# A change to a kernel

A Trainium2 kernel in raw Bass. Each change is traced through the code before it is run; then its result is given, and at the end why.

## The inputs

From the reference program:

~~~python
kernel_name = 'mk_gnn_ffn_d4_gnn_r32_7aec33'
~~~

The reference program's inputs, by name, type and shape:

~~~text
x: float32 [3125, 256]
src: int32 [53125]
dst: int32 [53125]
edge_attr_3: float32 [53125, 3]
edge_weight: float32 [53125]
L0_gnn_W_neigh: float32 [256, 256]
L0_gnn_W_self: float32 [256, 256]
L0_gnn_b_self: float32 [256]
L0_ffn_attention_mask: float32 [8, 1, 1, 128]
L0_ffn_wr: float32 [256, 1]
L0_ffn_br: float32 [1]
L0_ffn_w1: float32 [256, 1024]
L0_ffn_b1: float32 [1024]
L0_ffn_w2: float32 [1024, 256]
L0_ffn_b2: float32 [256]
L1_gnn_W: float32 [256, 256]
L1_gnn_a_src: float32 [8, 32]
L1_gnn_a_dst: float32 [8, 32]
L1_gnn_edge_W: float32 [256, 3]
L1_gnn_edge_b: float32 [256]
L1_gnn_bias: float32 [256]
L1_ffn_gate_w: float32 [256, 8]
L1_ffn_gate_b: float32 [8]
L1_ffn_w1: float32 [8, 256, 1024]
L1_ffn_b1: float32 [8, 1024]
L1_ffn_w2: float32 [8, 1024, 256]
L1_ffn_b2: float32 [8, 256]
L2_gnn_weight_l: float32 [256, 256]
L2_gnn_bias_l: float32 [256]
L2_gnn_weight_r: float32 [256, 256]
L2_gnn_bias_r: float32 [256]
L2_ffn_gamma: float32 [256]
L2_ffn_beta: float32 [256]
L2_ffn_Wr: float32 [256, 8]
L2_ffn_br: float32 [8]
L2_ffn_W1: float32 [8, 256, 512]
L2_ffn_b1: float32 [8, 512]
L2_ffn_W2: float32 [8, 512, 256]
L2_ffn_b2: float32 [8, 256]
L3_gnn_W1: float32 [256, 128]
L3_gnn_b1: float32 [128]
L3_gnn_W2: float32 [128, 256]
L3_gnn_b2: float32 [256]
L3_ffn_W1: float32 [256, 1024]
L3_ffn_b1: float32 [1024]
L3_ffn_Wg: float32 [1024, 8]
L3_ffn_bg: float32 [8]
L3_ffn_Wd: float32 [8, 1024, 256]
L3_ffn_bd: float32 [8, 256]
~~~

## The kernel

This version passes the check below. Parts that the changes do not touch are left out, as marked.

~~~python
import concourse.bass as bass
from concourse import mybir
from concourse.bass import ds
from contextlib import ExitStack
F32, I32, U32 = mybir.dt.float32, mybir.dt.int32, mybir.dt.uint32
ALU, ACT, AX = mybir.AluOpType, mybir.ActivationFunctionType, mybir.AxisListType
P = 128
NODES, D = 3125, 256
EDGES = 53125
NT = 26
ROWS = NT * P
FULL = NODES // P
# ... lines 13 to 19 left out
LN_FIRST = 12
BF16 = mybir.dt.bfloat16
ST = 25
SRC = ST * P
BANKS = 7
REGS = 32
CELLS = BANKS * 512
TC = ET // 4
WT = CELLS // P
class Core:
    pass
def tensors(nc, g, stack):
    def sb(name, shape, dt=F32):
        return stack.enter_context(nc.sbuf_tensor(g.tag + name, shape, dt))
    g.x = sb("x_nodes", [P, NT, D])
    g.xn = sb("xn_nodes", [P, NT, D])
    g.acc = sb("edge_sums", [P, NT, D])
    g.acct = sb("edge_sums_turned", [P, 2, ROWS])
    g.deg = sb("in_degree", [P, NT])
# ... lines 39 to 42 left out
    g.ident = sb("identity", [P, P])
    g.iota = sb("iota_row", [P, 2 * P])
    g.ones = sb("ones", [P, P])
    g.node_id = sb("node_id", [P, NT])
    g.eps = sb("eps", [P, 1])
    g.stats = sb("ln_stats", [P, NT, 6])
    g.mv = sb("ln_mean_var", [P, NT, 2])
    g.rstd = sb("ln_rstd", [P, NT])
    g.first_dst = sb("first_dst", [TC, 4])
# ... lines 52 to 57 left out
    g.ps = [stack.enter_context(nc.psum_tensor(f"bank{b}", [P, 512], F32)) for b in range(8)]
def load_graph(nc, g, a):
    with ExitStack() as stack:
        sem = lambda n: nc.alloc_semaphore(g.tag + n)
        x_cleared, x_loaded, idx_loaded = sem("x_cleared"), sem("x_loaded"), sem("idx_loaded")
        consts, ident0, win = sem("consts"), sem("ident_cleared"), sem("win_ready")
        win_sum, step = sem("win_sum"), sem("window_step")
        wi = stack.enter_context(nc.sbuf_tensor(g.tag + "window_tile", [1, ET], I32))
        df = stack.enter_context(nc.sbuf_tensor(g.tag + "dst_f", [P, ET], F32))
        block = stack.enter_context(nc.Block(g.tag + "load_graph"))
# ... lines 68 to 101 left out
        def _(pe):
            pe.wait_ge(win, 1)
            pe.wait_ge(consts, 7)
            nc.tensor.matmul(g.ps[0][:, 0:ET], g.ones[0:1, :], df[0:1, :], start=True, stop=True).then_inc(win_sum, 1)
# ... lines 106 to 119 left out
def layer_norm(nc, g, table, meanwhile=None):
    with ExitStack() as stack:
        sem = lambda n: nc.alloc_semaphore(g.tag + n)
        stat, aggr, root, inv, shifted, normed, scaled, stored = (sem("ln_" + n) for n in ("stat", "aggr", "root", "inv", "shifted", "normed", "scaled", "stored"))
        shift = stack.enter_context(nc.sbuf_tensor(g.tag + "ln_shift", [P, NT], F32))
        block = stack.enter_context(nc.Block(g.tag + "layer_norm"))
        halves, BY_ACT = ((0, LN_FIRST), (LN_FIRST, NT)), LN_FIRST + 4
        @block.vector
        def _(dve):
            def statistics(lo, hi):
                for t in range(lo, hi):
                    nc.vector.bn_stats(g.stats[:, t, :], g.x[:, t, :]).then_inc(stat, 1)
                dve.wait_ge(stat, hi)
                for t in range(lo, hi):
                    nc.vector.bn_aggr(g.mv[:, t, :], g.stats[:, t, :]).then_inc(aggr, 1)
# ... lines 135 to 150 left out
            def rooted(h):
                lo, hi = halves[h]
                act.wait_ge(aggr, hi)
                nc.scalar.activation(g.rstd[:, lo:hi], g.mv[:, lo:hi, 1], ACT.Sqrt, bias=g.eps[:, 0:1]).then_inc(root, 1)
            def normalize(lo, hi):
                for t in range(lo, hi):
                    nc.scalar.activation(g.xn[:, t, :], g.x[:, t, :], ACT.Identity, bias=shift[:, t:t + 1], scale=g.rstd[:, t:t + 1]).then_inc(scaled, 1)
# ... lines 158 to 189 left out
def turn_sums(nc, g, name, chunks, den_t=None, den=None):
    with ExitStack() as stack:
        turned, back = nc.alloc_semaphore(g.tag + name + "_turned"), [nc.alloc_semaphore(g.tag + name + f"_back{k}") for k in range(2)]
        block = stack.enter_context(nc.Block(g.tag + name + "_turn_sums"))
# ... lines 194 to 222 left out
def project(nc, g, name, weights, bias, width, stage, finish, chunks=2, meanwhile=None):
    K = len(weights)
    with ExitStack() as stack:
        sem = lambda n: nc.alloc_semaphore(g.tag + name + n)
        staged = [sem(f"_staged{k}") for k in range(K)]
        turned, lhs_ready, product, used = sem("_turned"), sem("_lhs_ready"), sem("_product"), sem("_used")
        rows = stack.enter_context(nc.sbuf_tensor(g.tag + name + "_rows", [P, 2, K, chunks * P], F32))
        lhs = stack.enter_context(nc.sbuf_tensor(g.tag + name + "_lhs", [P, 2, K * chunks * P], F32))
        block = stack.enter_context(nc.Block(g.tag + name))
# ... lines 232 to 237 left out
        def _(sp):
            if meanwhile is not None:
                meanwhile(sp)
        @block.gpsimd
        def _(pool):
            if any(who == "pool" for who, f in stage):
                with nc.gpsimd.Fori(0, NT // 2) as i:
                    for s in range(2):
                        staging(pool, "pool", 2 * i + s, s)
# ... lines 247 to 306 left out
        loaded = nc.alloc_semaphore(g.tag + name + "_loaded")
        block = stack.enter_context(nc.Block(g.tag + name + "_load"))
        @block.sync
        def _(sp):
            for dst, src in pairs:
                sp.dma_start(dst, src).then_inc(loaded, 16)
            sp.wait_ge(loaded, 16 * len(pairs))
def loads(nc, g, name, pairs):
    loaded = nc.alloc_semaphore(g.tag + name + "_loaded")
    def run(sp):
        for dst, src in pairs:
# ... lines 318 to 320 left out
def rows_in(w, c=P):
    return w.rearrange("(c p) n -> p c n", p=c)
def across(v):
    return v.rearrange("(o n) -> o n", o=1).to_broadcast([P, v.shape[0]])
def layer0_gnn(nc, g, a, table):
    with ExitStack() as stack:
        sb = lambda n, s: stack.enter_context(nc.sbuf_tensor(g.tag + n, s, F32))
        w_self, w_neigh, b_self, inv = sb("w_self", [P, 2, D]), sb("w_neigh", [P, 2, D]), sb("b_self", [1, D]), sb("inv_deg", [P, NT])
# ... lines 329 to 338 left out
        sem = lambda n: nc.alloc_semaphore(g.tag + "sum_" + n)
        sb = lambda n, s, d=F32: stack.enter_context(nc.sbuf_tensor(g.tag + "sum_" + n, s, d))
# ... lines 341 to 343 left out
        cleared, negated, far, hot, summed, added, rows_in_, row_key, stored, step, numbered, last_seen, lined, spread, ones_cast = (sem(n) for n in (
            "cleared", "negated", "far", "hot", "tile_summed", "tile_added", "rows_in", "row_key", "stored", "step", "numbered", "last_seen", "lined", "spread", "ones_cast"))
        matched, counted, turned, lifted, product, used, done = (sem(n) for n in (
            "matched", "counted", "turned", "lifted", "product", "used", "done"))
        zeros = sb("zeros", [P, SRC // 2])
        edge_w, left, addends = sb("edge_w", [P, ET]), sb("edge_w_left", [P, ET]), sb("addends", [P, ET, 4], BF16)
        rows, onehot, dist = sb("rows", [P, U, D]), sb("onehot", [P, 4, P]), sb("dist", [P, 2, P])
# ... lines 351 to 356 left out
        srcf, dstf, key, own, low, low_cell, high = (sb(n, [P, ET]) for n in ("srcf", "dstf", "key", "own", "low", "low_cell", "high"))
        high_i = sb("high_i", [P, ET], I32)
        xnt = g.acc[:, :, :].rearrange("p t d -> p (t d)").rearrange("p (c n) -> p c n", c=2)
        block = stack.enter_context(nc.Block(g.tag + "sum_edges"))
        SELF = 16
        sums = lambda t: g.ps[t % 4][:, 0:D]
# ... lines 363 to 418 left out
            def turn(n):
                if n >= 1:
                    pe.wait_ge(used, n)
                for c in range(2):
                    last = nc.tensor.transpose(g.ps[5][:, c * P:(c + 1) * P], g.xn[:, n, c * P:(c + 1) * P], g.ident[:, :])
                last.then_inc(turned, 1)
# ... lines 425 to 569 left out
        product, added = nc.alloc_semaphore(g.tag + "nb_product"), nc.alloc_semaphore(g.tag + "nb_added")
        block = stack.enter_context(nc.Block(g.tag + "neighbours"))
# ... lines 572 to 580 left out
        def _(dve):
            for t in range(NT):
                dve.wait_ge(product, t + 1)
                nc.vector.scalar_tensor_tensor(out=g.x[:, t, :], in0=g.ps[t % 8][:, 0:D], scalar=inv[:, t:t + 1], in1=g.x[:, t, :],
                                               op0=ALU.mult, op1=ALU.add).then_inc(added, 1)
            dve.wait_ge(added, NT)
def turn_nodes(nc, g, xnt):
    with ExitStack() as stack:
        turned, placed = nc.alloc_semaphore(g.tag + "turn_turned"), [nc.alloc_semaphore(g.tag + f"turn_placed{k}") for k in range(2)]
        block = stack.enter_context(nc.Block(g.tag + "turn_nodes"))
        placing = lambda t: (xnt[:, :, t * P:(t + 1) * P], g.ps[t % 4][:, 0:D].rearrange("p (c n) -> p c n", c=2))
        @block.tensor
        def _(pe):
            for t in range(NT):
                if t >= 4:
                    pe.wait_ge(placed[t % 2], (t - 4) // 2 + 1)
                nc.tensor.transpose(g.ps[t % 4][:, 0:P], g.xn[:, t, 0:P], g.ident[:, :])
                nc.tensor.transpose(g.ps[t % 4][:, P:D], g.xn[:, t, P:D], g.ident[:, :]).then_inc(turned, 1)
        @block.vector
        def _(dve):
            for t in range(0, NT, 2):
                dve.wait_ge(turned, t + 1)
                nc.vector.tensor_copy(*placing(t)).then_inc(placed[0], 1)
        @block.scalar
        def _(act):
            for t in range(1, NT, 2):
                act.wait_ge(turned, t + 1)
                nc.scalar.activation(*placing(t), ACT.Copy).then_inc(placed[1], 1)
# ... lines 609 to 616 left out
        sb = lambda n, s: stack.enter_context(nc.sbuf_tensor(g.tag + n, s, F32))
        wr, br = sb("wr_rows", [P, D]), sb("br", [P, 1])
        w1, b1, w2, b2 = sb("l0_w1", [P, 2, H0]), sb("l0_b1", [P, H0 // P]), sb("l0_w2", [P, H0 // P, D]), sb("l0_b2", [1, D])
# ... lines 620 to 631 left out
            before = s2.enter_context(nc.sbuf_tensor(g.tag + "before", [P, P], F32))
# ... lines 633 to 637 left out
            def _(pool):
                nc.gpsimd.affine_select(out=before[:, :], in_=g.ones[:, :], compare_op=ALU.is_gt, fill=0.0, base=0,
                                        pattern=[[-1, P]], channel_multiplier=1).then_inc(passed, 1)
                for t in range(0, NT):
                    nc.gpsimd.tensor_tensor(g.x[:, ds(t, 1), :], g.x[:, ds(t, 1), :], g.xn[:, ds(t, 1), :], ALU.add).then_inc(passed, 1)
                place_weights(nc, g, pool, 0, PLACED[0])
            @block.sync
            def _(sp):
                sp.wait_ge(copied, 1)
                sp.dma_start(scratch.rearrange("(t p) -> t p", p=P), score_rows[:, :]).then_inc(stored, 16)
                sp.wait_ge(stored, 16)
                sp.dma_start(srow[:, :], across(scratch)).then_inc(across_in, 16)
# ... lines 650 to 743 left out
        sb = lambda n, s, d=F32: stack.enter_context(nc.sbuf_tensor(g.tag + n, s, d))
        alpha, bias = sb("alpha", [P, ET, HEADS]), sb("bias", [P, D])
        dst = g.acc[:, :, :].rearrange("p t d -> p (t d)")[:, 0:CE + 2].bitcast(I32)
# ... lines 747 to 750 left out
    parts = nc.dram_tensor("attr_parts", (3, 3 * ET * P), BF16).ap()
    w_parts = nc.dram_tensor("edge_w_parts", (3, 4, D), BF16).ap()
    with ExitStack() as stack:
        sb = lambda n, s, d=F32: stack.enter_context(nc.sbuf_tensor(g.tag + n, s, d))
        hs, w_rows = sb("h_nodes", [P, NT, AW]), sb("edge_w_rows", [ENC, D], BF16)
# ... lines 756 to 761 left out
            stat, aggr, root, inv, shifted, by_dve, by_act = (sem(n) for n in ("stat", "aggr", "root", "inv", "shifted", "normed_dve", "normed_act"))
# ... lines 763 to 848 left out
                def rooted(h):
                    lo, hi = halves[h]
                    act.wait_ge(aggr, hi)
                    nc.scalar.activation(g.rstd[:, lo:hi], g.mv[:, lo:hi, 1], ACT.Sqrt, bias=g.eps[:, 0:1]).then_inc(root, 1)
                def normalize(lo, hi):
                    for t in range(lo, hi):
                        nc.scalar.activation(g.xn[:, t, :], g.x[:, t, :], ACT.Identity, bias=shift[:, t:t + 1], scale=g.rstd[:, t:t + 1]).then_inc(by_act, 1)
                def take(t):
                    act.wait_ge(turned, t + 1)
                    if t >= 4:
                        act.wait_ge(product, t - 3)
                    nc.scalar.activation(lhs[:, t % 4, :], g.ps[t % 2][:, 0:D], ACT.Copy).then_inc(lhs_ready, 1)
# ... lines 861 to 930 left out
        sem = lambda n: nc.alloc_semaphore(g.tag + "s_" + n)
# ... lines 932 to 934 left out
        hot, looked, encoded, relued, based, mixed, reduced = (sem(n) for n in (
            "hot", "looked_up", "encoded", "relued", "based", "mixed", "reduced"))
# ... lines 937 to 945 left out
        def _(pool):
            for t in range(ET):
                if t >= U and t % Q == 0:
                    pool.wait_ge(put[t // Q % PARTS], 16 * (t // U))
                nc.gpsimd.indirect_dma_start(rows[:, t % U, :], None, htable,
                                             bass.IndirectOffsetOnAxis(ap=g.srcc[:, t:t + 1].bitcast(U32), axis=0)).then_inc(gathered[t % U], 16)
# ... lines 952 to 997 left out
        def _(act):
            for t in range(ET):
                act.wait_ge(encoded, t + 1)
                if t >= 4:
                    act.wait_ge(mixed, t - 3)
                nc.scalar.activation(enc[:, t % 4, :], g.ps[t % 4][:, 0:D], ACT.Relu).then_inc(relued, 1)
# ... lines 1004 to 1059 left out
        def _(pool):
            nc.gpsimd.iota(dist[:, :], [[-1, P]], base=0, channel_multiplier=1).then_inc(diff, 1)
            place_weights(nc, g, pool, PLACED[0], PLACED[1])
# ... lines 1063 to 1199 left out
        def _(pool):
            nc.gpsimd.memset(no_edges[:, :], 0.0).then_inc(blank, 1)
            for t in range(ST):
                nc.gpsimd.tensor_tensor(g.x[:, t, :], g.x[:, t, :], bias[:, :], ALU.add).then_inc(biased, 1)
            place_weights(nc, g, pool, PLACED[1], ET)
# ... lines 1205 to 1294 left out
        def _(sp):
            sp.dma_start(table.rearrange("(t p) d -> p t d", p=P), src[:, :, :]).then_inc(table_stored, 16)
            sp.wait_ge(table_stored, 16)
# ... lines 1298 to 1464 left out
        def _(sp):
            for c, (lo, hi) in enumerate(chunks):
                for k in range(picks):
                    sp.dma_start(held[k][:, lo:hi, :], r.back[k * ROWS + lo * P:k * ROWS + hi * P, :].rearrange("(t p) d -> p t d", p=P)).then_inc(back_in[c], 16)
# ... lines 1469 to 1579 left out
            def normalize(lo, hi):
                for t in range(lo, hi):
                    nc.scalar.activation(out[:, t, :], g.x[:, t, :], ACT.Identity, bias=shift[:, t:t + 1], scale=scale2[:, t:t + 1]).then_inc(scaled, 1)
# ... lines 1583 to 1657 left out
def layer1_ffn(nc, g, a, table):
    with ExitStack() as stack:
# ... lines 1660 to 1668 left out
        with ExitStack() as s2:
            sem = lambda n: nc.alloc_semaphore(g.tag + "e_" + n)
            sb2 = lambda n, s: s2.enter_context(nc.sbuf_tensor(g.tag + "e_" + n, s, F32))
# ... lines 1672 to 1679 left out
            rows, xt, ht, y = sb2("rows", [P, 2, NR, D]), sb2("xt", [P, 2, SLOTS]), sb2("ht", [P, NF, SLOTS]), sb2("y", [P, 2, NR, D])
# ... lines 1681 to 1782 left out
            def _(pool):
                def take(e):
                    for n in range(NR):
                        take_rows(nc, r, table, rows[:, e % 2, n, :], e * NR + n).then_inc(taken[e % 2], 16)
# ... lines 1787 to 1803 left out
def layer2_ffn(nc, g, a, table):
    with ExitStack() as stack:
        sb = lambda n, s, d=F32: stack.enter_context(nc.sbuf_tensor(g.tag + n, s, d))
        r = new_route(nc, g, stack, "mo", 2, T2 * P)
        NC = H2 // P
        w1, w2 = sb("w1", [P, 2, E * H2]), sb("w2", [P, NC, E * D])
        flat = g.xn[:, :, :].rearrange("p t d -> p (t d)")
        b1, b2 = flat[:, 0:E * H2], flat[:, E * H2:E * (H2 + D)]
# ... lines 1812 to 1814 left out
        with ExitStack() as s2:
            sb2 = lambda n, s: s2.enter_context(nc.sbuf_tensor(g.tag + n, s, F32))
            gamma, beta, wr, br, logits = sb2("gamma", [P, D]), sb2("beta", [P, D]), sb2("wr", [P, 2, E]), sb2("br", [1, E]), sb2("logits", [P, NT, E])
            g_cols, b_cols = sb2("gamma_cols", [P, 2]), sb2("beta_cols", [P, 2])
            ready = nc.alloc_semaphore(g.tag + "mo_weights_loaded")
# ... lines 1820 to 1828 left out
        with ExitStack() as s2:
            sem = lambda n: nc.alloc_semaphore(g.tag + "e_" + n)
            IN, OUT = 8, 4
            loaded = [sem(f"loaded{s}") for s in range(IN)]
            stored = [sem(f"stored{s}") for s in range(OUT)]
            turned, xt_ready, hidden, biased, active, turned_h, ht_ready, product, copied = (sem(n) for n in (
                "turned", "xt_ready", "hidden", "biased", "active", "turned_h", "ht_ready", "product", "copied"))
            part = lambda k, lo, m, n: g.acct[:, k, lo:lo + m * n].rearrange("p (s n) -> p s n", s=m)
            rows, xt, h, ht, y = part(0, 0, IN, D), part(0, IN * D, 2, D), part(1, 0, 2, H2), part(1, 2 * H2, 2, H2), part(1, 4 * H2, OUT, D)
# ... lines 1838 to 1851 left out
            def _(pe):
                own = [nc.tensor.alloc_register(g.tag + f"owner{s}") for s in range(2)]
# ... lines 1854 to 1919 left out
            def _(dve):
                own = [nc.vector.alloc_register(g.tag + f"dve_owner{s}") for s in range(2)]
# ... lines 1922 to 1959 left out
def layer3_ffn(nc, g, a, table):
    NF = H3 // P
    with ExitStack() as stack:
        sb = lambda n, s, d=F32: stack.enter_context(nc.sbuf_tensor(g.tag + n, s, d))
        r = new_route(nc, g, stack, "top", 1, T3 * P)
        w1, b1, wd, bd = sb("w1", [P, 2, H3]), sb("b1", [P, NF]), sb("wd", [P, NF, E * D]), g.acc[:, :, :].rearrange("p t d -> p (t d)")[:, 0:E * D]
        with ExitStack() as s1:
# ... lines 1967 to 1970 left out
            with ExitStack() as s2:
                sem = lambda n: nc.alloc_semaphore(g.tag + "g_" + n)
                xnt = g.acct
                ht = s2.enter_context(nc.sbuf_tensor(g.tag + "g_ht", [P, NF, 2 * P], F32))
# ... lines 1975 to 1977 left out
                G = 2 * P
# ... lines 1979 to 1984 left out
                def _(pool):
                    nc.gpsimd.memset(zeros[:, :], 0.0).then_inc(blank, 1)
# ... lines 1987 to 2029 left out
        with ExitStack() as s2:
            sem = lambda n: nc.alloc_semaphore(g.tag + "e_" + n)
            sb2 = lambda n, s: s2.enter_context(nc.sbuf_tensor(g.tag + "e_" + n, s, F32))
            IN, OUT = 8, 4
            loaded, stored = [sem(f"loaded{s}") for s in range(IN)], [sem(f"stored{s}") for s in range(OUT)]
# ... lines 2035 to 2037 left out
            rows, y = g.acct[:, 0, 0:IN * D].rearrange("p (s d) -> p s d", d=D), g.acct[:, 1, 0:OUT * D].rearrange("p (s d) -> p s d", d=D)
            block = s2.enter_context(nc.Block(g.tag + "experts"))
            @block.tensor
            def _(pe):
                own = [nc.tensor.alloc_register(g.tag + f"owner{s}") for s in range(2)]
# ... lines 2043 to 2099 left out
            def _(dve):
                own = [nc.vector.alloc_register(g.tag + f"dve_owner{s}") for s in range(2)]
# ... lines 2102 to 2123 left out
def weighted_products(nc, g, a, table, bias):
    S, half, w = 6, SRC // 2, SRC // 8
    whole = NODES // P
    with ExitStack() as stack:
        sem = lambda n: nc.alloc_semaphore(g.tag + "b_" + n)
        sb = lambda n, s, d=F32: stack.enter_context(nc.sbuf_tensor(g.tag + "b_" + n, s, d))
        loaded = [sem(f"loaded{k}") for k in range(S)]
        stored, listed, fetched, used, done, lifted, numbered, biased = (sem(n) for n in (
# ... lines 2132 to 2136 left out
        rest = NODES - whole * P
        order = [(h, s) for h in range(2) for s in range(WT)]
        @block.sync
        def _(sp):
# ... lines 2141 to 2149 left out
            for i, (h, s) in enumerate(order):
                if i >= S:
                    sp.wait_ge(used, i - S + 1)
                sp.dma_start(weights[:, i % S, :], by_row[s * P:(s + 1) * P, h * half:(h + 1) * half]).then_inc(loaded[i % S], 16)
        @block.gpsimd
        def _(pool):
            nc.gpsimd.memset(idx[:, :, :], 0).then_inc(numbered, 1)
            pool.wait_ge(numbered, 1)
            nc.gpsimd.iota(idx[0:rest, 0, :], [[0, 2]], base=whole * P, channel_multiplier=1).then_inc(numbered, 1)
            pool.wait_ge(stored, 16)
            pool.wait_ge(listed, 16 * (WT - whole))
# ... lines 2161 to 2165 left out
        def _(pe):
            for i, (h, s) in enumerate(order):
                pe.wait_ge(loaded[i % S], 16 * (i // S + 1))
                if i == whole:
                    pe.wait_ge(fetched, 16 * (WT - whole))
                for c in range(2):
                    rows = g.xn[:, s, c * P:(c + 1) * P] if s < whole else extra[:, s - whole, c * P:(c + 1) * P]
# ... lines 2173 to 2180 left out
        def _(act):
            for h in range(2):
                for b in range(8):
# ... lines 2184 to 2187 left out
                    at = h * half + b % 4 * w
                    nc.scalar.activation(g.acct[:, b // 4, at:at + w], g.ps[b][:, 0:w], ACT.Copy).then_inc(lifted, 1)
        @block.vector
        def _(dve):
            nc.vector.tensor_tensor(bias[:, 0, :], bias[:, 0, :], bias[:, 1, :], ALU.add).then_inc(biased, 1)
            dve.wait_ge(biased, 1)
            nc.vector.tensor_tensor(g.x[:, 0:ST, :], g.x[:, 0:ST, :], bias[:, 0, :].unsqueeze(1).to_broadcast([P, ST, D]), ALU.add).then_inc(biased, 1)
            dve.wait_ge(biased, 2)
def layer2_sums(nc, g, wl, wr):
    with ExitStack() as stack:
        turned, placed, product, added = (nc.alloc_semaphore(g.tag + "o_" + n) for n in ("turned", "placed", "product", "added"))
# ... lines 2199 to 2202 left out
        def _(pe):
            def turn(t):
# ... lines 2205 to 2211 left out
            for t in range(ST):
                if t + AHEAD < ST:
                    turn(t + AHEAD)
                if t >= 4:
                    pe.wait_ge(added, t - 3)
                bank = g.ps[4 + t % 4][:, 0:D]
                for c in range(2):
                    nc.tensor.matmul(bank, g.acct[:, c, t * P:(t + 1) * P], wl[:, c, :], start=(c == 0), stop=False)
                pe.wait_ge(placed, t + 1)
                for c in range(2):
                    last = nc.tensor.matmul(bank, xnt[:, t % 4, c, :], wr[:, c, :], start=False, stop=(c == 1))
                last.then_inc(product, 1)
        @block.scalar
        def _(act):
            for t in range(ST):
                act.wait_ge(turned, t + 1)
                if t >= 4:
                    act.wait_ge(product, t - 3)
                nc.scalar.activation(xnt[:, t % 4, :, :], g.ps[t % 4][:, 0:D].rearrange("p (c n) -> p c n", c=2), ACT.Copy).then_inc(placed, 1)
        @block.vector
        def _(dve):
            for t in range(ST):
                dve.wait_ge(product, t + 1)
                nc.vector.tensor_tensor(g.x[:, t, :], g.x[:, t, :], g.ps[4 + t % 4][:, 0:D], ALU.add).then_inc(added, 1)
            dve.wait_ge(added, ST)
def layer2_gnn(nc, g, a, table):
    with ExitStack() as stack:
        sb = lambda n, s: stack.enter_context(nc.sbuf_tensor(g.tag + n, s, F32))
        wl, wr, bias = sb("wl", [P, 2, D]), sb("wr", [P, 2, D]), sb("bias", [P, 2, D])
        layer_norm(nc, g, None, loads(nc, g, "l2g", [(wl[:, :, :], rows_in(a.l2g_w_l)), (wr[:, :, :], rows_in(a.l2g_w_r)),
                                    (bias[:, 0, :], a.l2g_b_l.to_broadcast([P, D])), (bias[:, 1, :], a.l2g_b_r.to_broadcast([P, D]))]))
# ... lines 2243 to 2272 stand in the diff
        sb = lambda n, s, d=F32: stack.enter_context(nc.sbuf_tensor(g.tag + name + n, s, d))
        loaded = [sem(f"_loaded{k}") for k in range(S)]
        used, lifted, turned, cut, left, done, out_ready = (sem(n) for n in (
# ... lines 2276 to 2286 stand in the diff
                if s >= S:
                    sp.wait_ge(used, s - S + 1)
# ... lines 2289 to 2312 stand in the diff
                else:
                    pe.wait_ge(left, 2)
                for b in range(BANKS):
                    for c in range(4):
                        last = nc.tensor.matmul(g.ps[b][:, 0:width(b)], extra_parts[:, k, c * C3:(c + 1) * C3], owners[:, c, b * 512:b * 512 + width(b)],
                                                start=(b == BANKS - 1 and k == 0 and c == 0), stop=(k == 2 and c == 3))
                    if k == 2:
                        last.then_inc(done, 1)
# ... lines 2321 to 2326 stand in the diff
            act.wait_ge(turned, 1)
            nc.scalar.activation(extra_parts[:, 0, :], g.ps[7][0:TC, :], ACT.Copy).then_inc(cut, 1)
            act.wait_ge(left, 1)
            nc.scalar.activation(extra_parts[:, 1, :], extra_rest[:, :], ACT.Copy).then_inc(cut, 1)
            for b in range(0, BANKS - 1, 2):
                act.wait_ge(done, b + 1)
# ... lines 2333 to 2344 stand in the diff
            dve.wait_ge(cut, 2)
            nc.vector.tensor_tensor(extra_parts[:, 2, :], extra_rest[:, :], extra_parts[:, 1, :], ALU.subtract).then_inc(left, 1)
            for b in range(1, BANKS - 1, 2):
                dve.wait_ge(done, b + 1)
# ... lines 2349 to 2432 stand in the diff
            @block.tensor
            def _(pe):
                for t in range(ST):
                    if t >= 8:
                        pe.wait_ge(placed, t - 7)
                    nc.tensor.matmul(g.ps[t % 8][:, 0:D], out[:, t * P:(t + 1) * P], w2[:, :], start=True, stop=True).then_inc(product, 1)
            @block.vector
            def _(dve):
                for t in range(ST):
                    dve.wait_ge(product, t + 1)
                    nc.vector.scalar_tensor_tensor(out=g.x[:, t, :], in0=g.ps[t % 8][:, 0:D], scalar=dinv[:, t:t + 1], in1=g.x[:, t, :],
                                                   op0=ALU.mult, op1=ALU.add).then_inc(placed, 1)
                dve.wait_ge(placed, ST)
def store_out(nc, g, src, out):
    with ExitStack() as stack:
        stored = nc.alloc_semaphore("out_stored")
        block = stack.enter_context(nc.Block("store_out"))
        @block.sync
        def _(sp):
            sp.dma_start(out[0:FULL * P, :].rearrange("(t p) d -> p t d", p=P), src[:, 0:FULL, :]).then_inc(stored, 16)
            sp.dma_start(out[FULL * P:NODES, :], src[0:REST, FULL, :]).then_inc(stored, 16)
            sp.wait_ge(stored, 32)
def build(nc, a, out, stages):
    g = Core()
    g.tag = ""
    with ExitStack() as stack:
        tensors(nc, g, stack)
        table = nc.dram_tensor("xn_rows", (ROWS, D), F32).ap()
        load_graph(nc, g, a)
        for s in stages:
            g.tag = s.__name__ + "_"
# ... lines 2464 to 2515 left out
~~~

## The check

Each version is built for the chip and then run in the instruction-level simulator with its race detector on. The run must end, and the outputs must be finite and agree with the reference within bounds. A version can fail by a data race, a semaphore race, a deadlock, NaN or inf, wrong values, a read of memory that it has not written, or a refusal by the build. The simulator fills memory that was never written with NaN and refuses most reads of bytes that still belong to an earlier tile.

## Change 1, to the kernel above

~~~diff
--- before.py
+++ after.py
@@ -2243,30 +2243,230 @@
         weighted_products(nc, g, a, table, bias)
         layer2_sums(nc, g, wl, wr)
 C3 = 128
-def split_rows(nc, g, name, rows, parts):
-    with ExitStack() as stack:
-        cut, left = nc.alloc_semaphore(g.tag + name + "_cut"), nc.alloc_semaphore(g.tag + name + "_left")
-        rest = stack.enter_context(nc.sbuf_tensor(g.tag + name + "_rest", [P, ST // 5, 5 * C3], F32))
-        block = stack.enter_context(nc.Block(g.tag + name))
-        N, n = ST // 5, 5 * C3
-        at = lambda k, c: parts[:, k, c * n:(c + 1) * n]
-        @block.scalar
-        def _(act):
-            for c in range(N):
-                nc.scalar.activation(at(0, c), rows[:, c * n:(c + 1) * n], ACT.Copy).then_inc(cut, 1)
-            for c in range(N):
-                act.wait_ge(left, c + 1)
-                nc.scalar.activation(at(1, c), rest[:, c, :], ACT.Copy).then_inc(cut, 1)
-        @block.vector
-        def _(dve):
-            for c in range(N):
-                dve.wait_ge(cut, c + 1)
-                nc.vector.tensor_tensor(rest[:, c, :], rows[:, c * n:(c + 1) * n], at(0, c), ALU.subtract).then_inc(left, 1)
-            for c in range(N):
-                dve.wait_ge(cut, N + c + 1)
-                nc.vector.tensor_tensor(at(2, c), rest[:, c, :], at(1, c), ALU.subtract).then_inc(left, 1)
-            dve.wait_ge(left, 2 * N)
-def count_products(nc, g, name, parts, owners, out, own=None, ready=None, before=None, beside=None):
+def cut_high(nc, parts, values, lo, hi):
+    return nc.scalar.activation(parts[:, 0, lo:hi], values[:, lo:hi], ACT.Copy)
+def cut_middle(nc, parts, rest, lo, hi):
+    return nc.scalar.activation(parts[:, 1, lo:hi], rest, ACT.Copy)
+def leave_rest(nc, parts, values, rest, lo, hi):
+    return nc.vector.tensor_tensor(rest, values[:, lo:hi], parts[:, 0, lo:hi], ALU.subtract)
+def cut_low(nc, parts, rest, lo, hi):
+    return nc.vector.tensor_tensor(parts[:, 2, lo:hi], rest, parts[:, 1, lo:hi], ALU.subtract)
+class Front:
+    def __init__(self, nc, g, a, stack, k):
+        sem = lambda n: nc.alloc_semaphore(g.tag + "front_" + n)
+        sb = lambda n, s, d=F32: stack.enter_context(nc.sbuf_tensor(g.tag + "front_" + n, s, d))
+        self.nc, self.g, self.a, self.k = nc, g, a, k
+        (self.loaded, self.stat, self.aggr, self.root, self.inv, self.shifted, self.by_act, self.by_dve, self.turned, self.lhs_ready, self.product,
+         self.evicted, self.high, self.middle, self.rested, self.low, self.listed, self.rooted, self.degrees, self.own_ready, self.owned, self.offset, self.biased) = (sem(n) for n in (
+            "loaded", "stat", "aggr", "root", "inv", "shifted", "by_act", "by_dve", "turned", "lhs_ready", "product",
+            "evicted", "high", "middle", "rested", "low", "listed", "rooted", "degrees", "own_ready", "owned", "offset", "biased"))
+        self.lhs, self.rest = (v.rearrange("p (s d) -> p s d", s=n) for v, n in ((k.out[:, 0:4 * D], 4), (k.out[:, 4 * D:4 * D + 10 * C3], 2)))
+        self.shift_ln = sb("ln_shift", [P, NT])
+        self.halves, self.BY_ACT = ((0, LN_FIRST), (LN_FIRST, ST)), LN_FIRST + 4
+        self.chunks = [(5 * c * C3, 5 * (c + 1) * C3) for c in range(ST // 5)]
+        self.owners_ready, self.owners_count = self.owned, 4
+    def sync(self, sp):
+        k, a = self.k, self.a
+        for dst, src in ((k.w1[:, :, :], rows_in(a.l3g_w1)), (k.w2[:, :], a.l3g_w2), (k.b1[:, :], across(a.l3g_b1)), (k.b2[:, :], a.l3g_b2.to_broadcast([P, D]))):
+            sp.dma_start(dst, src).then_inc(self.loaded, 16)
+    def gpsimd(self, pool):
+        nc, g, k = self.nc, self.g, self.k
+        nc.gpsimd.iota(k.nodes, [[1, SRC]], base=0, channel_multiplier=0, allow_small_or_imprecise_dtypes=True).then_inc(self.listed, 1)
+        pool.wait_ge(self.loaded, 64)
+        pool.wait_ge(self.by_act, self.BY_ACT)
+        pool.wait_ge(self.by_dve, ST - self.BY_ACT)
+        for t in range(ST):
+            nc.gpsimd.tensor_tensor(g.x[:, t, :], g.x[:, t, :], k.b2[:, :], ALU.add).then_inc(self.biased, 1)
+        pool.wait_ge(self.biased, ST)
+    def tensor(self, pe):
+        nc, g = self.nc, self.g
+        def turn(t):
+            if t < self.BY_ACT:
+                pe.wait_ge(self.by_act, t + 1)
+            else:
+                pe.wait_ge(self.by_dve, t - self.BY_ACT + 1)
+            if t >= 2:
+                pe.wait_ge(self.lhs_ready, t - 1)
+            for c in range(2):
+                last = nc.tensor.transpose(g.ps[t % 2][:, c * P:(c + 1) * P], g.xn[:, t, c * P:(c + 1) * P], g.ident[:, :])
+            last.then_inc(self.turned, 1)
+        def multiply(t):
+            if t == 0:
+                pe.wait_ge(self.loaded, 64)
+            if t >= 3:
+                pe.wait_ge(self.evicted, t - 2)
+            pe.wait_ge(self.lhs_ready, t + 1)
+            for c in range(2):
+                last = nc.tensor.matmul(g.ps[2 + t % 3][:, 0:C3], self.lhs[:, t % 4, c * P:(c + 1) * P], self.k.w1[:, c, :], start=(c == 0), stop=(c == 1))
+            last.then_inc(self.product, 1)
+        turn(0)
+        for t in range(ST):
+            if t + 1 < ST:
+                turn(t + 1)
+            multiply(t)
+        pe.wait_ge(self.evicted, ST)
+    def parts_ready(self, pe, s):
+        if s % 5 == 0:
+            pe.wait_ge(self.low, s // 5 + 1)
+    def scalar(self, act):
+        nc, g = self.nc, self.g
+        def rooted(h):
+            lo, hi = self.halves[h]
+            act.wait_ge(self.aggr, hi)
+            nc.scalar.activation(g.rstd[:, lo:hi], g.mv[:, lo:hi, 1], ACT.Sqrt, bias=g.eps[:, 0:1]).then_inc(self.root, 1)
+        def normalize(lo, hi):
+            for t in range(lo, hi):
+                nc.scalar.activation(g.xn[:, t, :], g.x[:, t, :], ACT.Identity, bias=self.shift_ln[:, t:t + 1], scale=g.rstd[:, t:t + 1]).then_inc(self.by_act, 1)
+        def take(t):
+            act.wait_ge(self.turned, t + 1)
+            if t >= 4:
+                act.wait_ge(self.product, t - 3)
+            nc.scalar.activation(self.lhs[:, t % 4, :], g.ps[t % 2][:, 0:D], ACT.Copy).then_inc(self.lhs_ready, 1)
+        def high(c):
+            act.wait_ge(self.evicted, 5 * c + 5)
+            cut_high(nc, self.k.parts, self.k.hs, *self.chunks[c]).then_inc(self.high, 1)
+        def middle(c):
+            act.wait_ge(self.rested, c + 1)
+            cut_middle(nc, self.k.parts, self.rest[:, c % 2, :], *self.chunks[c]).then_inc(self.middle, 1)
+        nc.scalar.activation(self.k.dinv[:, :], g.deg[:, :], ACT.Sqrt, bias=g.ones[:, 0:1]).then_inc(self.rooted, 1)
+        rooted(0)
+        act.wait_ge(self.shifted, 1)
+        normalize(0, 4)
+        for t in range(4):
+            normalize(t + 4, t + 5)
+            take(t)
+        normalize(8, LN_FIRST)
+        rooted(1)
+        act.wait_ge(self.shifted, 2)
+        normalize(LN_FIRST, self.BY_ACT)
+        for t in range(4, ST):
+            take(t)
+            if t >= 7 and t % 5 == 2:
+                high(t // 5 - 1)
+            if t >= 9 and t % 5 == 4:
+                middle(t // 5 - 1)
+        high(ST // 5 - 1)
+        middle(ST // 5 - 1)
+    def vector(self, dve):
+        nc, g, k = self.nc, self.g, self.k
+        def statistics(lo, hi):
+            for t in range(lo, hi):
+                nc.vector.bn_stats(g.stats[:, t, :], g.x[:, t, :]).then_inc(self.stat, 1)
+            dve.wait_ge(self.stat, hi)
+            for t in range(lo, hi):
+                nc.vector.bn_aggr(g.mv[:, t, :], g.stats[:, t, :]).then_inc(self.aggr, 1)
+        def invert(h):
+            lo, hi = self.halves[h]
+            dve.wait_ge(self.root, h + 1)
+            nc.vector.reciprocal(g.rstd[:, lo:hi], g.rstd[:, lo:hi]).then_inc(self.inv, 1)
+            dve.wait_ge(self.inv, h + 1)
+            nc.vector.scalar_tensor_tensor(out=self.shift_ln[:, lo:hi], in0=g.mv[:, lo:hi, 0], scalar=-1.0, in1=g.rstd[:, lo:hi],
+                                           op0=ALU.mult, op1=ALU.mult).then_inc(self.shifted, 1)
+        def rest(c):
+            if c >= 2:
+                dve.wait_ge(self.low, c - 1)
+            dve.wait_ge(self.high, c + 1)
+            leave_rest(nc, k.parts, k.hs, self.rest[:, c % 2, :], *self.chunks[c]).then_inc(self.rested, 1)
+        def low(c):
+            dve.wait_ge(self.middle, c + 1)
+            cut_low(nc, k.parts, self.rest[:, c % 2, :], *self.chunks[c]).then_inc(self.low, 1)
+        statistics(0, LN_FIRST)
+        invert(0)
+        dve.wait_ge(self.rooted, 1)
+        nc.vector.reciprocal(k.dinv[:, :], k.dinv[:, :]).then_inc(self.degrees, 1)
+        statistics(LN_FIRST, ST)
+        invert(1)
+        for t in range(self.BY_ACT, ST):
+            nc.vector.tensor_scalar(g.xn[:, t, :], g.x[:, t, :], g.mv[:, t, 0:1], g.rstd[:, t:t + 1],
+                                    ALU.subtract, ALU.mult).then_inc(self.by_dve, 1)
+        dve.wait_ge(self.degrees, 1)
+        nc.vector.tensor_tensor(k.dinv2[:, :], k.dinv[:, :], k.dinv[:, :], ALU.mult).then_inc(self.degrees, 1)
+        nc.vector.tensor_copy(k.own[:, :], g.ident[:, :]).then_inc(self.own_ready, 1)
+        for t in range(ST):
+            dve.wait_ge(self.product, t + 1)
+            nc.vector.tensor_scalar(k.hs[:, t * C3:(t + 1) * C3], g.ps[2 + t % 3][:, 0:C3], k.dinv[:, t:t + 1], None, ALU.mult).then_inc(self.evicted, 1)
+            if t >= 8 and t % 5 == 3:
+                rest(t // 5 - 1)
+            if t >= 11 and t % 5 == 1:
+                low(t // 5 - 2)
+        low(ST // 5 - 2)
+        rest(ST // 5 - 1)
+        low(ST // 5 - 1)
+        dve.wait_ge(self.listed, 1)
+        for c in range(4):
+            nc.vector.tensor_scalar(k.owners[:, c, :], k.nodes[0:TC, :], g.first_dst[:, c:c + 1], None, ALU.is_equal).then_inc(self.owned, 1)
+        dve.wait_ge(self.loaded, 64)
+        nc.vector.tensor_tensor(k.shift.rearrange("p (t d) -> p t d", d=C3), k.b1[:, :].unsqueeze(1).to_broadcast([P, ST, C3]),
+                                k.dinv[:, 0:ST].unsqueeze(2).to_broadcast([P, ST, C3]), ALU.mult).then_inc(self.offset, 1)
+        dve.wait_ge(self.own_ready, 1)
+        dve.wait_ge(self.degrees, 2)
+        dve.wait_ge(self.offset, 1)
+class Middle:
+    def __init__(self, nc, g, stack, k):
+        sem = lambda n: nc.alloc_semaphore(g.tag + "mid_" + n)
+        self.nc, self.g, self.k = nc, g, k
+        self.turned, self.added, self.scaled, self.shifted, self.relued, self.high, self.rested, self.middle, self.low = (sem(n) for n in (
+            "turned", "added", "scaled", "shifted", "relued", "high", "rested", "middle", "low"))
+        self.rest = k.out[:, 0:8 * C3].rearrange("p (s d) -> p s d", s=2)
+        self.span = lambda b: (4 * b * C3, min(4 * b + 4, ST) * C3)
+        self.owners_ready, self.owners_count = None, 0
+    def sync(self, sp):
+        pass
+    def gpsimd(self, pool):
+        pass
+    def tensor(self, pe):
+        nc, g = self.nc, self.g
+        for t in range(ST):
+            last = nc.tensor.transpose(g.ps[t // 4][:, t % 4 * P:(t % 4 + 1) * P], self.k.out[:, t * P:(t + 1) * P], g.ident[:, :])
+            if t % 4 == 3 or t == ST - 1:
+                last.then_inc(self.turned, 1)
+        pe.wait_ge(self.added, BANKS)
+    def parts_ready(self, pe, s):
+        if s % 4 == 0:
+            pe.wait_ge(self.low, s // 4 + 1)
+    def scalar(self, act):
+        nc, hs, parts = self.nc, self.k.hs, self.k.parts
+        def relu(b):
+            lo, hi = self.span(b)
+            act.wait_ge(self.shifted, b + 1)
+            nc.scalar.activation(hs[:, lo:hi], hs[:, lo:hi], ACT.Relu).then_inc(self.relued, 1)
+            act.wait_ge(self.relued, b + 1)
+            cut_high(nc, parts, hs, lo, hi).then_inc(self.high, 1)
+        def middle(b):
+            lo, hi = self.span(b)
+            act.wait_ge(self.rested, b + 1)
+            cut_middle(nc, parts, self.rest[:, b % 2, 0:hi - lo], lo, hi).then_inc(self.middle, 1)
+        relu(0)
+        for b in range(BANKS):
+            middle(b)
+            if b + 1 < BANKS:
+                relu(b + 1)
+    def vector(self, dve):
+        nc, g, hs, parts = self.nc, self.g, self.k.hs, self.k.parts
+        for b in range(BANKS):
+            lo, hi = self.span(b)
+            dve.wait_ge(self.turned, b + 1)
+            nc.vector.tensor_tensor(hs[:, lo:hi], hs[:, lo:hi], g.ps[b][:, 0:hi - lo], ALU.add).then_inc(self.added, 1)
+        def shift(b):
+            lo, hi = self.span(b)
+            n, v = (hi - lo) // C3, hs[:, lo:hi].rearrange("p (t d) -> p t d", d=C3)
+            dve.wait_ge(self.added, b + 1)
+            nc.vector.tensor_tensor(v, v, self.k.dinv2[:, 4 * b:4 * b + n].unsqueeze(2).to_broadcast([P, n, C3]), ALU.mult).then_inc(self.scaled, 1)
+            dve.wait_ge(self.scaled, b + 1)
+            nc.vector.tensor_tensor(hs[:, lo:hi], hs[:, lo:hi], self.k.shift[:, lo:hi], ALU.add).then_inc(self.shifted, 1)
+        shift(0)
+        for b in range(BANKS):
+            lo, hi = self.span(b)
+            r = self.rest[:, b % 2, 0:hi - lo]
+            if b >= 2:
+                dve.wait_ge(self.low, b - 1)
+            dve.wait_ge(self.high, b + 1)
+            leave_rest(nc, parts, hs, r, lo, hi).then_inc(self.rested, 1)
+            if b + 1 < BANKS:
+                shift(b + 1)
+            dve.wait_ge(self.middle, b + 1)
+            cut_low(nc, parts, r, lo, hi).then_inc(self.low, 1)
+def count_products(nc, g, name, lead, parts, owners, out, own=None):
     S = 5
     with ExitStack() as stack:
         sem = lambda n: nc.alloc_semaphore(g.tag + name + n)
@@ -2276,11 +2476,13 @@
             "_used", "_lifted", "_turned", "_cut", "_left", "_done", "_out_ready"))
         counts, extra = sb("_counts", [P, S, CELLS], BF16), sb("_extra", [P, ET])
         extra_parts, extra_rest = sb("_extra_parts", [TC, 3, 4 * C3], BF16), g.xn[0:TC, 0:2, :].rearrange("p t d -> p (t d)")
+        lead = lead(stack)
         block = stack.enter_context(nc.Block(g.tag + name))
         tail = 512 * (BANKS - 1)
         width = lambda b: 512 if b < BANKS - 1 else NODES - tail
         @block.sync
         def _(sp):
+            lead.sync(sp)
             sp.wait_ge(g.counts_in[0], 16 * 32 * (ET // 64 + 1))
             sp.wait_ge(g.counts_in[1], 16 * 32 * (ET // 64))
             for s in range(ST):
@@ -2289,24 +2491,26 @@
                 sp.dma_start(counts[:, s % S, :], g.counts[s * P * CELLS:(s + 1) * P * CELLS, :].rearrange("(p n) o -> p (n o)", p=P)).then_inc(loaded[s % S], 16)
         @block.tensor
         def _(pe):
+            lead.tensor(pe)
             for s in range(ST):
                 pe.wait_ge(loaded[s % S], 16 * (s // S + 1))
+                lead.parts_ready(pe, s)
+                if own is not None and s == ST - 1:
+                    for t in range(ST):
+                        w = min(P, NODES - t * P)
+                        for k in range(3):
+                            nc.tensor.matmul(g.ps[t // 4][:, t % 4 * P:t % 4 * P + w], parts[:, k, t * P:(t + 1) * P], own[:, 0:w], start=False, stop=False)
                 for k in range(3):
                     for b in range(BANKS):
                         last = nc.tensor.matmul(g.ps[b][:, :], parts[:, k, s * P:(s + 1) * P], counts[:, s % S, b * 512:(b + 1) * 512],
                                                 start=(s == 0 and k == 0), stop=(s == ST - 1 and k == 2 and b == BANKS - 1))
                 last.then_inc(used, 1)
-                if own is not None and s == 0:
-                    for t in range(ST):
-                        w = min(P, NODES - t * P)
-                        for k in range(3):
-                            nc.tensor.matmul(g.ps[t // 4][:, t % 4 * P:t % 4 * P + w], parts[:, k, t * P:(t + 1) * P], own[:, 0:w], start=False, stop=False)
             pe.wait_ge(lifted, 2)
             for c in range(4):
                 last = nc.tensor.transpose(g.ps[7][0:TC, c * P:(c + 1) * P], extra[:, c * TC:(c + 1) * TC], g.ident[:, :])
             last.then_inc(turned, 1)
-            if ready is not None:
-                pe.wait_ge(ready, 4)
+            if lead.owners_ready is not None:
+                pe.wait_ge(lead.owners_ready, lead.owners_count)
             for k in range(3):
                 if k < 2:
                     pe.wait_ge(cut, k + 1)
@@ -2321,6 +2525,7 @@
         @block.scalar
         def _(act):
             first = NODES - tail
+            lead.scalar(act)
             act.wait_ge(used, ST)
             nc.scalar.activation(extra[:, :].rearrange("p (c k) -> p k c", c=4), g.ps[BANKS - 1][:, first:first + ET].rearrange("p (k c) -> p k c", c=4), ACT.Copy).then_inc(lifted, 1)
             nc.scalar.activation(out[:, tail:SRC], g.ps[BANKS - 1][:, 0:SRC - tail], ACT.Copy).then_inc(lifted, 1)
@@ -2333,12 +2538,10 @@
                 nc.scalar.activation(out[:, b * 512:(b + 1) * 512], g.ps[b][:, :], ACT.Copy).then_inc(out_ready, 1)
         @block.gpsimd
         def _(pool):
-            if beside is not None:
-                beside(pool)
+            lead.gpsimd(pool)
         @block.vector
         def _(dve):
-            if before is not None:
-                before(dve)
+            lead.vector(dve)
             dve.wait_ge(turned, 1)
             dve.wait_ge(cut, 1)
             nc.vector.tensor_tensor(extra_rest[:, :], g.ps[7][0:TC, :], extra_parts[:, 0, :], ALU.subtract).then_inc(left, 1)
@@ -2349,84 +2552,19 @@
                 nc.vector.tensor_copy(out[:, b * 512:(b + 1) * 512], g.ps[b][:, :]).then_inc(out_ready, 1)
             dve.wait_ge(done, BANKS)
             nc.vector.tensor_tensor(out[:, tail:NODES], out[:, tail:NODES], g.ps[BANKS - 1][:, 0:NODES - tail], ALU.add).then_inc(out_ready, 1)
-def hidden_rows(nc, g, out, hs, dinv2, shift):
-    with ExitStack() as stack:
-        sem = lambda n: nc.alloc_semaphore(g.tag + "mid_" + n)
-        turned, added, scaled, shifted, relued = (sem(n) for n in ("turned", "added", "scaled", "shifted", "relued"))
-        block = stack.enter_context(nc.Block(g.tag + "hidden_rows"))
-        span = lambda b: (4 * b * C3, min(4 * b + 4, ST) * C3)
-        @block.tensor
-        def _(pe):
-            for t in range(ST):
-                last = nc.tensor.transpose(g.ps[t // 4][:, t % 4 * P:(t % 4 + 1) * P], out[:, t * P:(t + 1) * P], g.ident[:, :])
-                if t % 4 == 3 or t == ST - 1:
-                    last.then_inc(turned, 1)
-        @block.scalar
-        def _(act):
-            for b in range(BANKS):
-                lo, hi = span(b)
-                act.wait_ge(shifted, b + 1)
-                nc.scalar.activation(hs[:, lo:hi], hs[:, lo:hi], ACT.Relu).then_inc(relued, 1)
-            act.wait_ge(relued, BANKS)
-        @block.vector
-        def _(dve):
-            for b in range(BANKS):
-                lo, hi = span(b)
-                n, v = (hi - lo) // C3, hs[:, lo:hi]
-                dve.wait_ge(turned, b + 1)
-                nc.vector.tensor_tensor(v, v, g.ps[b][:, 0:hi - lo], ALU.add).then_inc(added, 1)
-                dve.wait_ge(added, b + 1)
-                per_node = dinv2[:, 4 * b:4 * b + n].unsqueeze(2).to_broadcast([P, n, C3])
-                nc.vector.tensor_tensor(v.rearrange("p (t d) -> p t d", d=C3), v.rearrange("p (t d) -> p t d", d=C3), per_node, ALU.mult).then_inc(scaled, 1)
-                dve.wait_ge(scaled, b + 1)
-                nc.vector.tensor_tensor(v, v, shift[:, lo:hi], ALU.add).then_inc(shifted, 1)
 def layer3_gnn(nc, g, a, table):
     with ExitStack() as stack:
         sb = lambda n, s, d=F32: stack.enter_context(nc.sbuf_tensor(g.tag + n, s, d))
-        w1, w2, b1, b2 = sb("w1", [P, 2, C3]), sb("w2", [P, D]), sb("b1", [P, C3]), sb("b2", [P, D])
-        dinv, dinv2, own = sb("dinv", [P, NT]), sb("dinv2", [P, NT]), sb("own", [P, P], BF16)
-        owners, parts = sb("owners", [TC, 4, SRC], BF16), sb("parts", [P, 3, ST * C3], BF16)
-        nodes, hs = g.acct[:, 0, 0:SRC], g.acct[:, 1, :]
+        k = Core()
+        k.w1, k.w2, k.b1, k.b2 = sb("w1", [P, 2, C3]), sb("w2", [P, D]), sb("b1", [P, C3]), sb("b2", [P, D])
+        k.dinv, k.dinv2, k.own = sb("dinv", [P, NT]), sb("dinv2", [P, NT]), sb("own", [P, P], BF16)
+        k.owners, k.parts = sb("owners", [TC, 4, SRC], BF16), sb("parts", [P, 3, ST * C3], BF16)
+        k.nodes, k.hs = g.acct[:, 0, 0:SRC], g.acct[:, 1, :]
         sums = g.acc[:, :, :].rearrange("p t d -> p (t d)")
-        out, shift = sums[:, 0:SRC], sums[:, ROWS:ROWS + SRC]
-        layer_norm(nc, g, None, loads(nc, g, "l3g", [(w1[:, :, :], rows_in(a.l3g_w1)), (w2[:, :], a.l3g_w2), (b1[:, :], across(a.l3g_b1)), (b2[:, :], a.l3g_b2.to_broadcast([P, D]))]))
-        with ExitStack() as s2:
-            step, rooted, listed = nc.alloc_semaphore(g.tag + "dinv_step"), nc.alloc_semaphore(g.tag + "dinv_rooted"), nc.alloc_semaphore(g.tag + "dinv_listed")
-            block = s2.enter_context(nc.Block(g.tag + "dinv"))
-            @block.gpsimd
-            def _(pool):
-                nc.gpsimd.iota(nodes, [[1, SRC]], base=0, channel_multiplier=0, allow_small_or_imprecise_dtypes=True).then_inc(listed, 1)
-                pool.wait_ge(listed, 1)
-            @block.scalar
-            def _(act):
-                nc.scalar.activation(dinv[:, :], g.deg[:, :], ACT.Sqrt, bias=g.ones[:, 0:1]).then_inc(rooted, 1)
-            @block.vector
-            def _(dve):
-                nc.vector.tensor_copy(own[:, :], g.ident[:, :]).then_inc(step, 1)
-                dve.wait_ge(rooted, 1)
-                nc.vector.reciprocal(dinv[:, :], dinv[:, :]).then_inc(step, 1)
-                dve.wait_ge(step, 2)
-                nc.vector.tensor_tensor(dinv2[:, :], dinv[:, :], dinv[:, :], ALU.mult).then_inc(step, 1)
-                dve.wait_ge(step, 3)
-        project(nc, g, "gcn1", [w1], None, C3,
-                [("pool", lambda out, t: nc.gpsimd.tensor_copy(out, g.xn[:, ds(t, 1), :]))],
-                lambda dve, bank, t, s: nc.vector.tensor_scalar(hs[:, ds(t * C3, C3)], bank, dinv[:, ds(t, 1)], None, ALU.mult))
-        split_rows(nc, g, "split1", hs, parts)
-        ready, biased = nc.alloc_semaphore(g.tag + "owners_ready"), nc.alloc_semaphore(g.tag + "biased")
-        def before(dve):
-            for c in range(4):
-                nc.vector.tensor_scalar(owners[:, c, :], nodes[0:TC, :], g.first_dst[:, c:c + 1], None, ALU.is_equal).then_inc(ready, 1)
-            nc.vector.tensor_tensor(shift.rearrange("p (t d) -> p t d", d=C3), b1[:, :].unsqueeze(1).to_broadcast([P, ST, C3]),
-                                    dinv[:, 0:ST].unsqueeze(2).to_broadcast([P, ST, C3]), ALU.mult).then_inc(ready, 1)
-            dve.wait_ge(ready, 5)
-        def beside(pool):
-            for t in range(ST):
-                nc.gpsimd.tensor_tensor(g.x[:, t, :], g.x[:, t, :], b2[:, :], ALU.add).then_inc(biased, 1)
-            pool.wait_ge(biased, ST)
-        count_products(nc, g, "gcn_sum1", parts, owners, out, ready=ready, before=before, beside=beside)
-        hidden_rows(nc, g, out, hs, dinv2, shift)
-        split_rows(nc, g, "split2", hs, parts)
-        count_products(nc, g, "gcn_sum2", parts, owners, out, own=own)
+        k.out, k.shift = sums[:, 0:SRC], sums[:, ROWS:ROWS + SRC]
+        w2, dinv, out = k.w2, k.dinv, k.out
+        count_products(nc, g, "gcn_sum1", lambda stack: Front(nc, g, a, stack, k), k.parts, k.owners, k.out)
+        count_products(nc, g, "gcn_sum2", lambda stack: Middle(nc, g, stack, k), k.parts, k.owners, k.out, own=k.own)
         with ExitStack() as s2:
             product, placed = nc.alloc_semaphore(g.tag + "end_product"), nc.alloc_semaphore(g.tag + "end_placed")
             block = s2.enter_context(nc.Block(g.tag + "gcn_end"))
~~~

### Trace

**Step 1. The hunks.**
- Hunk 1 removes `split_rows` and adds four cut helpers and the classes `Front` (23 semaphores, an SBUF `ln_shift`, scratch inside `k.out`, banks 0-4) and `Middle` (9 semaphores, scratch in `k.out`, banks 0-6).
- Hunk 2 allocates `lead` inside `count_products`, and `lead.sync` runs before the `counts_in` waits.
- Hunk 3 adds `lead.tensor` and `parts_ready`, moves the `own` matmuls from after s=0 to before the products of s=24, and renames the `ready` wait.
- Hunks 4 and 5 call the lead on ACT, Pool and DVE.
- Hunk 6 removes `hidden_rows`, the layer norm, dinv, project and split blocks, and passes buffers through `k`.

**Step 2. Names and scratch.** `Front` unpacks 11+12 names from 11+12 strings, and `Middle` unpacks 9 from 9. No attribute shadows a method: semaphores are called `high`, `middle` and `rooted`, and the functions of those names are local. `k.out` is 3200 floats: lhs takes 0-1024 and rest takes 1024-2304 as two slots of 640, the width of a chunk. `k.shift` starts at 3328. In `Middle`, rest is 0-1024 as two slots of 512, and the widest span is 512. All shapes agree.

**Step 3. Start of Front on ACT and DVE.** `statistics(0, 12)` waits stat 12, then raises aggr to 12. `rooted(0)` waits 12, and `invert(0)` waits root 1, inverts, waits inv 1, then raises shifted. `normalize(0, 4)` waits shifted 1. The second half waits aggr 25, root 2, inv 2 and shifted 2. Is any same-engine read too early? The mv read follows root, which follows aggr; the rstd read follows the inv wait. `by_act` reaches 4+4+4+4=16=BY_ACT, and `by_dve` reaches 9. Every tile 0-24 is normalized once.

**Step 4. Tile 25.** The old norm covered 26 tiles and the new one 25. The products use s below 25, hs chunks end at 3200, and the closing block loops over ST. No printed reader in this layer needs tile 25.

**Step 5. PE, ACT and DVE rings in Front.** `turn(t)` rewrites bank t%2 after `lhs_ready >= t-1`, which is exactly take(t-2). `take(t)` rewrites slot t%4 after `product >= t-3`, which is multiply(t-4). `multiply(t)` rewrites bank 2+t%3 after `evicted >= t-2`, which is eviction t-3. At t=3 it waits evicted 1, and at t=24 it waits 22. The banks of turns (0,1) and products (2,3,4) are disjoint, so ACT and DVE do not meet in one bank.

**Step 6. Can the start deadlock?** ACT takes tiles 0-3 before `rooted(1)`. take(3) needs turn(3), which PE issues after multiply(1); multiply(0) to multiply(2) wait on no eviction. DVE meanwhile waits only on `rooted` 1, ACT's first instruction, and then does the second statistics. After `shifted` 2 and its nine tiles, DVE evicts tile 0 and multiply(3) can go. No cycle is formed.

**Step 7. The interleaved cuts.** ACT issues high(0..3) after take 7, 12, 17, 22 and high(4) at the end; middle(0..3) after take 9, 14, 19, 24 and middle(4) at the end. DVE issues rest(0..3) after evictions 8, 13, 18, 23 and low(0..2) after 11, 16, 21, then low(3), rest(4), low(4). Does c=0 cross? high(0) needs evicted 5. rest(0), after eviction 8, needs high 1, which comes after take(7), already done. middle(0), after take(9), needs rested 1; turn(9) was issued before multiply(8), so take(9) is available, and eviction 8 needs only take(8). low(0) after eviction 11 needs product 12, thus takes 10 and 11, which ACT reaches once middle(0) is served. At the end middle(3) needs rested 4 from eviction 23, and high(4) needs evicted 25, which DVE reaches before waiting in low(3). All waits can be met.

**Step 8. Rest slots and parts.** rest(2) reuses slot 0 after low 1; low(0) had waited middle 1, so ACT's read is also over. rest(4) waits low 3. low(c)'s own read of rest is ordered through rested → middle → DVE. PE waits `low >= s//5+1` at s=0, 5, 10, 15, 20, and chunk c holds exactly tiles 5c to 5c+4. It also waits evicted 25 before the first `start=True` on banks 0-6, and that implies every take has read banks 0 and 1.

**Step 9. Pool and g.x.** The in-place add of b2 could overtake readers. Pool waits loaded 64, by_act 16 and by_dve 9. Those cover both sets of normalizing reads, and the last follows all bn_stats. The adds end under `biased` ST. The iota's consumer waits `listed` 1. All of Pool's operands are in SBUF.

**Step 10. Constants.** `dinv` is inverted after `rooted` 1, and its DVE readers follow `degrees` 1. `owned` reaches 4 before PE reads owners. b1 is read after loaded 64. w1 and w2 are covered by PE's wait for all four DMAs (4·16=64), so sharing one semaphore is sound. own, dinv2 and shift are waited for at the end.

**Step 11. Scratch against results in out.** ACT writes out after `used` 25. PE's products followed low 5, so lhs and rest have been read. extra_rest overlays xn tiles 0 and 1, and DVE writes it after the count's `turned`, later than every turn on PE.

**Step 12. Middle.** PE turns out into banks 0-6 and raises turned at t=3, 7, ..., 23, 24: seven times. DVE adds each bank after its own turned and so waits turned 7 before any leave_rest touches out; no transpose still reads it. PE waits added 7 before overwriting the banks. shift(b) is ordered by added b+1 and scaled b+1, relu by shifted, and cut_high by relued. For b=0: high 1, rested 1, shift(1), middle 1, low 1. ACT runs middle(0) and then relu(1), whose shifted 2 is raised before DVE waits middle 1. For b=2, low 1 frees slot 0. For b=6 the span is 3072-3200 and nothing follows. There is no cycle.

**Step 13. The moved own matmuls.** They read parts of all tiles. At s=24 PE waits low 24//4+1=7, so all are ready. They use `start=False` on columns whose written bits were set at s=0 by 512-wide writes; the Trainium skill's PSUM page says such a matmul adds there. The last w is 3125-3072=53. The sum is the same in another order, and the closing stop comes after them.

**Step 14. Values and resources.** relu(dinv²·(sum+hs)+dinv·b1) is unchanged, with the same three bf16 parts. Space while count_products is open grows by ln_shift, 104 bytes per partition; the separate rest buffers go. The full total and the semaphore pool's handling sit in left-out lines.

**Step 15. Forecast.** No fault was found. The riskiest new access is Middle's rest slots inside `k.out`, which PE is transposing; `dve.wait_ge(self.turned, b + 1)`, run through b=6 before the first leave_rest, closes it. What doubt remains is over resources not printed. The version is expected to pass.

Verdict before the run: it passes the check (chance of passing: 88 in 100).

### Result

The version passed the check. It also gave the right result on a Trainium2 chip.

## Why change 1 passed

A near version failed with a data race:

~~~text
RaceCondition: Single-core race (core 0)
READ(layer3_gnn_parts) without proper synchronization with prior op WRITE(layer3_gnn_parts) which is Activation instruction #2753, but this READ is only synchronized with Activation instructions through #2751.
Prior Instruction I-54643 : ACT Activation wait:S[layer3_gnn_mid_relued]>=7 out=[dt.bfloat16@layer3_gnn_parts_set+3072:[[9600, 128], [1, 128]]] in=[dt.float32@edge_sums_turned_set+6400:[[6656, 128], [1, 128]], 0, 1, 0] func=ActivationFunctionType.Copy  update:S[layer3_gnn_mid_high]++1
[cut]
~~~

From that version to this one:

~~~diff
--- before.py
+++ after.py
@@ -2496,4 +2496,9 @@
                 pe.wait_ge(loaded[s % S], 16 * (s // S + 1))
                 lead.parts_ready(pe, s)
+                if own is not None and s == ST - 1:
+                    for t in range(ST):
+                        w = min(P, NODES - t * P)
+                        for k in range(3):
+                            nc.tensor.matmul(g.ps[t // 4][:, t % 4 * P:t % 4 * P + w], parts[:, k, t * P:(t + 1) * P], own[:, 0:w], start=False, stop=False)
                 for k in range(3):
                     for b in range(BANKS):
@@ -2501,9 +2506,4 @@
                                                 start=(s == 0 and k == 0), stop=(s == ST - 1 and k == 2 and b == BANKS - 1))
                 last.then_inc(used, 1)
-                if own is not None and s == ST - 2:
-                    for t in range(ST):
-                        w = min(P, NODES - t * P)
-                        for k in range(3):
-                            nc.tensor.matmul(g.ps[t // 4][:, t % 4 * P:t % 4 * P + w], parts[:, k, t * P:(t + 1) * P], own[:, 0:w], start=False, stop=False)
             pe.wait_ge(lifted, 2)
             for c in range(4):
~~~

The easiest place to break is the `own` block. It reads `parts[:, k, t * P:(t + 1) * P]` for every t up to 24, while `Middle` is still cutting `parts` span by span. `parts_ready` waits only when `s % 4 == 0`: for `low` 6 at s=20, and for 7 at s=24. In this version the block sits under `s == ST - 1`, after `lead.parts_ready(pe, s)`, so `pe.wait_ge(self.low, s // 4 + 1)` has already waited for 7.

The near version ran the block under `s == ST - 2`, after the products of s=23, with only `low` 6 behind it. Its t=24 reads start at 24·128 = 3072. The message's write is at `parts` +3072 under `layer3_gnn_mid_relued` >= 7: the `cut_high` of b=6. Synchronised "through #2751" fits `middle(5)`, with `relu(6)` and that cut next on ACT (likely). The middle and low parts of b=6 were equally unordered, though the message does not name them.

The rule, that PE may read a span only after its `low` count, comes from the code, and the message confirms it. The moved block still adds, since s=0 set the written bits of those columns (PSUM page).

The trace in hindsight. The forecast was right. Step 13 decided it: s=24 waits for `low` 24//4+1 = 7 before the `own` matmuls read all 25 tiles. That is the wait the near version lacked. Step 15 ranked the rest slots in `k.out` as riskier, but the near run broke at `parts`, which step 13 had closed. Steps 4 and 14 leaned on left-out lines (readers of tile 25, full space, the semaphore pool). The pass settles these for the simulator, and the right result on the chip settles them there for that run.

To carry over. When a block that reads all tiles of a buffer moves into a loop that waits for the buffer piece by piece, compute the last wait passed before the block and compare it with the highest tile read. Here 6 against 7 separates a race from a pass.
